# A change to a kernel

A Trainium2 kernel in raw Bass. Each change is traced through the code before it is run; then its result is given, and at the end why.

## The inputs

From the reference program:

~~~python
kernel_name = 'mk_prb_d2_jaxref_r8_d66a27'
~~~

The reference program's inputs, by name, type and shape:

~~~text
L0_attn_x: float32 [4, 1024, 128]
L0_attn_w_qkv: float32 [384, 128]
L0_attn_w_proj: float32 [128, 128]
L0_attn_b_proj: float32 [128]
L0_attn_w_dwc: float32 [128, 3]
L0_attn_b_dwc: float32 [128]
L0_ffn_W_fc: float32 [512, 128]
L0_ffn_W_proj: float32 [128, 512]
L1_attn_norm_scale: float32 [128]
L1_attn_Wq: float32 [128, 128]
L1_attn_Wk: float32 [128, 128]
L1_attn_Wv: float32 [128, 128]
L1_attn_Wo: float32 [128, 128]
L1_ffn_w_gate: float32 [352, 128]
L1_ffn_w_up: float32 [352, 128]
L1_ffn_w_down: float32 [128, 352]
~~~

## The kernel

This version passes the check below. Parts that the changes do not touch are left out, as marked.

~~~python
from contextlib import ExitStack
import numpy as np
import concourse.bass as bass
from concourse import mybir
ALU = mybir.AluOpType
ACT = mybir.ActivationFunctionType
AX_X = mybir.AxisListType.X
F32 = mybir.dt.float32
BF16 = mybir.dt.bfloat16
I32 = mybir.dt.int32
P = 128
B, T, C = 4, 1024, 128
H, D = 16, 8
TT = T // P
CT = 4
NCH = TT // CT
W = CT * P
F0 = 512
FB = F0 // P
# ... lines 20 to 26 stand in the diff
KA = 96
KM = KA + 3
EPS0 = 1e-6
EPS_LN = 1e-5
# ... lines 31 to 40 left out
        for _ in range(5):
# ... lines 42 to 57 left out
def build(nc, x, wqkvT, wp0T, bp0, wdwc, bdwc, wfcT, wpfT, nscale, wq, wk, wv, wo, wgu, wd,
          ident_d, blockones_d, headsel_d, cossin_d, strip_d, out):
    ctx = ExitStack()
    with ctx:
        def sb(name, shape, dt=F32):
            return ctx.enter_context(nc.sbuf_tensor(name, shape, dt))
        def sem(name):
            return ctx.enter_context(nc.semaphore(name))
# ... lines 66 to 77 left out
        nsc = sb("nsc", [P, 1])
        w_q = sb("w_q", [P, C])
        w_k = sb("w_k", [P, C])
        w_v = sb("w_v", [P, C])
# ... lines 82 to 89 stand in the diff
        identb = sb("identb", [P, P], BF16)
        bones = sb("bones", [P, P])
        hsel = sb("hsel", [P, H])
        cossin = sb("cossin", [P, 2, T])
        strip = sb("strip", [P, T])
        half = sb("half", [P, TT])
        x_all = sb("x_all", [P, B * TT, C])
        v_all = sb("v_all", [P, NG, TT, HG * D])
        o_all = sb("o_all", [P, NG, TT, HG * D])
        mean2 = sb("mean2", [P, B * TT])
        rs2 = sb("rs2", [P, B * TT])
        area = sb("area", [P, AREA])
        class Layout:
            def __init__(self):
                self.at = 0
            def __call__(self, shape, dt=F32):
                n = int(np.prod(shape)) * (2 if dt == BF16 else 4) // 4
                flat = area[:, self.at:self.at + n]
                self.at += n
                assert self.at <= AREA, self.at
                if dt != F32:
                    flat = flat.bitcast(dt)
                if len(shape) == 1:
                    return flat
                names = "abcd"[:len(shape)]
                return flat.rearrange(f"p ({' '.join(names)}) -> p {' '.join(names)}",
                                      **dict(zip(names[1:], shape[1:])))
        w1 = Layout()
# ... lines 118 to 137 left out
        relu = w1([FB, W])
        h0 = w1([FB, W])
# ... lines 140 to 146 left out
        xa = w1([TT, C])
        xaT = w1([T])
        rc = w1([2, W])
        rsn = w1([2, W])
# ... lines 151 to 157 stand in the diff
        probs = w2([2, HG, W])
        vg = [w2([TT, HG, 32]) for _ in range(2)]
        mx = w2([2, CT, HG])
        mres = w2([CT, HG])
        mp = w2([2, CT, 3, HG], BF16)
# ... lines 163 to 185 stand in the diff
        PD = ctx.enter_context(nc.psum_tensor("PD", [P, 512], F32))
        weights_in = sem("weights_in")
        wide_in = sem("wide_in")
        setup_v = sem("setup_v")
# ... lines 190 to 194 left out
        pool_chain = sem("pool_chain")
# ... lines 196 to 213 left out
        relu_ready = sem("relu_ready")
        h0_ready = sem("h0_ready")
# ... lines 216 to 236 left out
        stage_in = sem("stage_in")
# ... lines 238 to 243 left out
        mT_ready = sem("mT_ready")
        m_in = sem("m_in")
        scored = sem("scored")
        exp_ready = sem("exp_ready")
# ... lines 248 to 252 left out
        o_ready = sem("o_ready")
# ... lines 254 to 256 left out
        ffn_chain = sem("ffn_chain")
        xq_ready = sem("xq_ready")
        xq_turned = sem("xq_turned")
        xqT_ready = sem("xqT_ready")
        gu_ready = sem("gu_ready")
        silu_ready = sem("silu_ready")
        hb_ready = sem("hb_ready")
        hq_ready = sem("hq_ready")
        h_turned = sem("h_turned")
        hT_ready = sem("hT_ready")
        os_ready = sem("os_ready")
        os_turned = sem("os_turned")
# ... lines 269 to 278 stand in the diff
        step_w = [W - max(0, s * P - c * W) for c, s in STEPS]
        units_of, u, spent = [], 0, 0
        for k in range(NS):
            n0 = u
            while u < len(UNITS) and (k == NS - 1 or
                                      spent + (UNITS[u][0] + 1) * P <= HG * sum(step_w[:k + 1]) + P):
# ... lines 285 to 291 stand in the diff
                eng.sem_inc(held, 1)
        def phase1_over(eng):
            eng.wait_ge(v1_ready, 1 + NCH * B)
            eng.wait_ge(v1_taken, 1 + NCH * B)
            eng.wait_ge(hi_ready, NCH * B)
            eng.wait_ge(parts_ready, 1 + 2 * NCH * B)
            eng.wait_ge(rope_taken, 1 + NCH * B)
            eng.wait_ge(parts_out, 1 + 96 * NCH * B)
        def groups(eng, body):
            body(0, 0, True, False)
            with eng.Fori(0, (NG - 2) // 2) as m:
# ... lines 303 to 314 stand in the diff
                self.eng, self.s, self.base, self.n = eng, s, 0, 0
            def link(self, ins):
                self.n += 1
                ins.then_inc(self.s, 1)
                self.eng.wait_ge(self.s, self.base + self.n)
        @block.sync
        def _(sp):
            for s in from_one:
                sp.sem_inc(s, 1)
            loads = [(w_qkv, wqkvT), (w_p0, wp0T), (dwc, wdwc), (dwb, bdwc), (w_fc, wfcT),
                     (nsc, nscale), (w_q, wq), (w_k, wk), (w_v, wv), (w_o, wo),
                     (ident, ident_d), (bones, blockones_d), (hsel, headsel_d), (strip, strip_d)]
            sp.dma_start(x_all[:, 0:TT, :], x[0].rearrange("(n p) c -> p n c", p=P)).then_inc(x_in, 16)
            for dst, src in loads:
                sp.dma_start(dst[:, :], src).then_inc(weights_in, 16)
# ... lines 330 to 336 stand in the diff
                sp.wait_ge(x_in, 16 * b)
                sp.dma_start(x_all[:, TT * b:TT * (b + 1), :],
                             x[b].rearrange("(n p) c -> p n c", p=P)).then_inc(x_in, 16)
            with sp.Fori(0, B) as b:
                for c in range(NCH):
                    sp.wait_ge(parts_ready, 1 + 2 * (NCH * b + c + 1))
                    for z, scratch in ((0, qparts), (1, kparts)):
                        dst = scratch[bass.ds(b * H, H), :, c * W:(c + 1) * W]
# ... lines 345 to 348 left out
            def load_stack(n, par):
                for dst, src, moves in ((qst[par], qparts, ((0, 0, D), (D, 0, 2 * D), (3 * D, 0, 3 * D))),
                                        (kst[par], kparts, ((0, D, 2 * D), (2 * D, 2 * D, D), (3 * D, 0, 3 * D)))):
                    for row, part, rows in moves:
                        heads = src[bass.ds(n * HG, HG), part:part + rows, :]
                        sp.dma_start(dst[row:row + rows, :, :], heads.rearrange("h r t -> r h t")).then_inc(stage_in, 16)
            def load_m(n, par, c):
                sp.wait_ge(mT_ready, 2 * n + c + 1)
                sp.dma_start(qst[par][KA:KM, :, c * W:(c + 1) * W], mT[0:3 * HG, c, :]).then_inc(m_in, 16)
            sp.wait_ge(p2_const, 1)
            load_stack(0, 0)
            load_m(0, 0, 0)
            def sp_group(n, par, first, final):
                if not final:
                    if not first:
                        sp.wait_ge(scored, HG * NS * n)
                    load_stack(n + 1, 1 - par)
                load_m(n, par, 1)
# ... lines 367 to 377 stand in the diff
            mm = nc.tensor.matmul
            tr = nc.tensor.transpose
            pe.wait_ge(setup_v, 1)
            mm(PD[:, 0:C], dwb_wide[:, :], w_p0[:, :], start=True, stop=True).then_inc(setup_pe, 1)
# ... lines 382 to 388 stand in the diff
            pe.wait_ge(setup_pool, 1)
            with pe.Fori(0, B) as b:
                q = NCH * b
                for c in range(NCH):
# ... lines 393 to 460 left out
                for c in range(NCH):
# ... lines 462 to 475 left out
                    for i in range(CT):
                        t0 = (c * CT + i) * P
                        last = mm(PD[:, i * P:(i + 1) * P], xaT[:, t0:t0 + P], ws_v[:, :], start=True, stop=True)
                    last.then_inc(v1_ready, 1)
            phase1_over(pe)
# ... lines 481 to 489 stand in the diff
                    sw = min(512, w - s0)
# ... lines 491 to 496 stand in the diff
                    last = tr(PD[0:3 * HG, 0:W // 2].bitcast(BF16)[:, i * P:(i + 1) * P],
                              mp[:, c, i].rearrange("p r j -> p (r j)"), identb[:, :])
                last.then_inc(m_turned, 1)
            def probs_v(n, par, k):
                c, s = STEPS[k]
                off = max(0, s * P - c * W)
                pe.wait_ge(exp_ready, HG * (NS * n + k + 1))
# ... lines 504 to 511 left out
                              probs[:, k % 2, j, off:W], start=(s == 0), stop=(s == CT * (c + 1) - 1))
                last.then_inc(pv_done, 1)
            def turn_o(k):
                pe.wait_ge(oc_ready, k + 1)
# ... lines 516 to 609 stand in the diff
            ch = Chain(act, act_chain)
            act.wait_ge(setup_pe, 2)
            act.wait_ge(setup_pool, 1)
            nc.scalar.activation(w_gu[:, 0:6 * P].rearrange("p (a n) -> p a n", a=2), PA[:, 0:2, 0:3 * P], ACT.Copy)
            nc.scalar.activation(w_d[:, 0:2, :], PA[:, 2, 0:2 * P].rearrange("p (a n) -> p a n", a=2), ACT.Copy)
            nc.scalar.activation(w_d[0:96, 2, :], PA[0:96, 2, 2 * P:3 * P], ACT.Copy).then_inc(setup_act, 1)
            with act.Fori(0, B) as b:
                q = NCH * b
                for c in range(NCH):
                    act.wait_ge(xn_turned, 1 + q + c + 1)
                    act.wait_ge(v1_ready, 1 + q)
                    av(xnT[:, c * W:(c + 1) * W], PC[:, :], ACT.Copy).then_inc(xnT_ready, 1)
                    act.wait_ge(qk_taken, 1 + q + c + 1)
                    act.wait_ge(kv_ready, 1 + q)
                    av(v0[:, c * CT:(c + 1) * CT, 0:C], PA[:, :, 2 * C:3 * C], ACT.Copy).then_inc(v0_taken, 1)
                    for f in range(FB):
                        act.wait_ge(fc_ready, 2 * FB * b + FB * c + f + 1)
                        av(relu[:, f, :], PB[:, f % 2, :], ACT.Relu).then_inc(relu_ready, 1)
                        act.wait_ge(relu_ready, 1 + 2 * FB * b + FB * c + f + 1)
                        act.wait_ge(y_ready, 1 + q + c)
                        av(h0[:, f, :], relu[:, f, :], ACT.Square).then_inc(h0_ready, 1)
# ... lines 631 to 641 left out
                for c in range(NCH):
# ... lines 643 to 654 left out
                    av(parts[:, 1, 2, :], qkr[:, 1, :], ACT.Copy).then_inc(hi_ready, 1)
            phase1_over(act)
            def take_m(n, c):
# ... lines 658 to 660 left out
                av(mT[0:3 * HG, c, :], PD[0:3 * HG, 0:W // 2].bitcast(BF16), ACT.Copy).then_inc(mT_ready, 1)
            def take_o(n, c):
                k = 2 * n + c
                act.wait_ge(pv_done, NS * n + (CT if c == 0 else NS))
                if not (isinstance(k, int) and k == 0):
                    act.wait_ge(o_turned, k)
                av(oc[:, :], PC[:, :], ACT.Copy).then_inc(oc_ready, 1)
            take_m(0, 0)
            def act_group(n, par, first, final):
                for k, (c, s) in enumerate(STEPS):
                    off = max(0, s * P - c * W)
                    if not (first and k < 2):
                        act.wait_ge(pv_done, NS * n + k - 1)
# ... lines 674 to 712 stand in the diff
            ch = Chain(pool, pool_chain)
            nc.gpsimd.memset(half[:, :], -0.5)
            nc.gpsimd.memset(v0[:, :, C:C + 1], 1.0)
# ... lines 716 to 719 left out
            pool.wait_ge(setup_v, 3)
            ch.n = 0
            with pool.Fori(0, B) as b:
# ... lines 723 to 731 left out
                for c in range(NCH):
                    pool.wait_ge(sq_ready, q + c + 1)
                    pool.wait_ge(q_turned, 1 + q + c)
                    tt(qk[:, :, :], sq[:, :, :], qk2[:, :, :], ALU.mult).then_inc(cube_ready, 1)
# ... lines 736 to 744 left out
                for c in range(NCH):
# ... lines 746 to 758 left out
                    for z in range(2):
                        last = tt(lo[z], qkr[:, z, :], hm[:, z, :], ALU.subtract).then_inc(parts_ready, 1)
                assert ch.n == G_LINKS, ch.n
            phase1_over(pool)
            for par in range(2):
                nc.gpsimd.memset(vg[par][:, :, :, :], 0.0)
                nc.gpsimd.memset(qst[par][:, :, :], 0.0)
                nc.gpsimd.memset(kst[par][:, :, :], 0.0).then_inc(pool_chain, 1)
            pool.wait_ge(pool_chain, G_LINKS * B + 2)
            for par in range(2):
                last = nc.gpsimd.memset(vg[par][:, :, :, D:D + 1], 1.0)
            last.then_inc(pool_chain, 1)
            pool.wait_ge(pool_chain, G_LINKS * B + 3)
# ... lines 772 to 774 left out
            pool.wait_ge(p2_const, 1)
            def load_v(n, par):
                nc.gpsimd.tensor_copy(vg[par][:, :, :, 0:D],
# ... lines 778 to 783 stand in the diff
                        off = s * P - c * W
                        hold(pool, exp_ready, HG * (NS * n + k + 1))
                        pr = probs[:, k % 2, :, off:off + P]
                        nc.gpsimd.affine_select(out=pr, in_=pr, pattern=[[0, HG], [1, P]], compare_op=ALU.is_ge,
                                                fill=0.0, base=0, channel_multiplier=-1).then_inc(masked, 1)
                    if k == CT and not final:
# ... lines 790 to 804 stand in the diff
        def _(dve):
# ... lines 806 to 813 stand in the diff
                link(v.reciprocal(rscale, scale))
# ... lines 815 to 834 stand in the diff
                src = ws[:, n, :].rearrange("p (h z d) -> p h z d", z=2, d=D // 2)
                dst = ws[:, n + 1, :].rearrange("p (h z d) -> p h z d", z=2, d=D // 2)
                for z in range(2):
# ... lines 838 to 844 left out
            v.tensor_tensor(bias0[:, :], PD[:, 0:C], bp_wide[:, :], ALU.add).then_inc(setup_v, 1)
# ... lines 846 to 952 left out
            def split_m(n, c):
# ... lines 954 to 958 left out
                v.tensor_scalar(mp[:, c, :, 0, :], m, -1.0, None, ALU.mult).then_inc(split_chain, 1)
                dve.wait_ge(split_chain, k + 1)
                v.scalar_tensor_tensor(mres[:, :, :], m, -1.0, mp[:, c, :, 0, :], ALU.mult, ALU.subtract).then_inc(split_chain, 1)
# ... lines 962 to 964 left out
                v.tensor_tensor(mp[:, c, :, 2, :], mres[:, :, :], mp[:, c, :, 1, :], ALU.subtract).then_inc(m_split, 1)
            def norm_o(n, c):
                k = 2 * n + c
                dve.wait_ge(o_turned, k + 1)
                po = PD[:, :].rearrange("p (i j e) -> p i j e", i=CT, j=HG)
                v.reciprocal(ro[:, :, :], po[:, :, :, D]).then_inc(ro_ready, 1)
                dve.wait_ge(ro_ready, k + 1)
# ... lines 972 to 1032 stand in the diff
    a = {k: np.asarray(v) for k, v in inputs.items()}
    f = np.float32
    gu = np.zeros((6 * P, C), f)
    gu[0:I1] = a["L1_ffn_w_gate"]
    gu[I1:2 * I1] = a["L1_ffn_w_up"]
    ident = np.eye(P, dtype=f)
# ... lines 1039 to 1047 left out
    data = [
        a["L0_attn_x"], a["L0_attn_w_qkv"].T, a["L0_attn_w_proj"].T, a["L0_attn_b_proj"][None, :],
        a["L0_attn_w_dwc"], a["L0_attn_b_dwc"][:, None], a["L0_ffn_W_fc"].T, a["L0_ffn_W_proj"].T,
        a["L1_attn_norm_scale"][:, None], a["L1_attn_Wq"], a["L1_attn_Wk"], a["L1_attn_Wv"], a["L1_attn_Wo"],
        gu, a["L1_ffn_w_down"], ident, blockones, headsel, cossin, strip,
    ]
# ... lines 1054 to 1062 left out
~~~

## The check

Each version is built for the chip and then run in the instruction-level simulator with its race detector on. The run must end, and the outputs must be finite and agree with the reference within bounds. A version can fail by a data race, a semaphore race, a deadlock, NaN or inf, wrong values, a read of memory that it has not written, or a refusal by the build. The simulator fills memory that was never written with NaN and refuses most reads of bytes that still belong to an earlier tile.

## Change 1, to the kernel above

~~~diff
--- before.py
+++ after.py
@@ -20,7 +20,12 @@
 I1 = 352
 I1P = 384
 IB = I1P // P
+IH = I1 // 2
 BLK = 16
+FT = 2
+XB = FT * C // BLK
+HB = FT * I1 // BLK
+NBW = 6 * P // BLK + I1 // BLK
 HG = 4
 G = H // HG
 NG = B * G
@@ -82,8 +87,8 @@
         w_o = sb("w_o", [P, C])
         ws = sb("ws", [P, 4, C])
         ws_v = sb("ws_v", [P, C])
-        wblk = sb("wblk", [P, 70, BLK])
-        wblkq = sb("wblkq", [P, 70, BLK])
+        wblk = sb("wblk", [P, NBW, BLK])
+        wblkq = sb("wblkq", [P, NBW, BLK])
         w_gu = sb("w_gu", [P, 6 * P])
         w_d = sb("w_d", [P, IB, C])
         ident = sb("ident", [P, P])
@@ -151,7 +156,6 @@
         qkr = w1([2, W])
         hm = w1([2, W])
         parts = w1([2, 3, W], BF16)
-        p1_area = w1.at
         w2 = Layout()
         qst = [w2([HG, T], BF16) for _ in range(2)]
         kst = [w2([HG, T], BF16) for _ in range(2)]
@@ -163,23 +167,25 @@
         mT = w2([2, W], BF16)
         oc = w2([W])
         ro = w2([CT, HG])
-        w3 = Layout()
-        w3.at = w2.at
-        xf = w3([CT, C])
-        xq = w3([CT, C])
-        fy = w3([CT, I1P])
-        fe = w3([CT, I1P])
-        xqT = w3([W])
-        sg = w3([2, I1])
-        hb = w3([CT, I1])
-        hq = w3([CT, I1P])
-        hT = w3([2, IB, P])
-        oS = w3([CT, G, HG * D])
-        oT = w3([W])
-        xo = w3([CT, C])
-        fa = w3([CT * I1 // BLK])
-        fs = w3([CT * I1 // BLK])
-        fr = w3([CT * I1 // BLK])
+        xf = w2([FT, C])
+        xq = w2([FT, C])
+        fy = w2([FT * C])
+        fe = w2([FT * C])
+        xqT = w2([FT * P])
+        gub = w2([2, FT, I1])
+        sg = w2([FT, I1])
+        hb = w2([FT, I1])
+        hy = w2([FT * I1])
+        he = w2([FT * I1])
+        hq = w2([FT, I1P])
+        hT = w2([FT, IB, P])
+        fax, fsx, frx = w2([XB]), w2([XB]), w2([XB])
+        fah, fsh, frh = w2([HB]), w2([HB]), w2([HB])
+        oS = [w2([CT, G, HG * D]) for _ in range(2)]
+        oT = [w2([W]) for _ in range(2)]
+        xo = [w2([CT, C]) for _ in range(2)]
+        def blocks(flat, nb):
+            return flat.rearrange("p (k e) -> p k e", k=nb)
         PA = ctx.enter_context(nc.psum_tensor("PA", [P, 4, 512], F32))
         PB = ctx.enter_context(nc.psum_tensor("PB", [P, 2, 512], F32))
         PC = ctx.enter_context(nc.psum_tensor("PC", [P, 512], F32))
@@ -269,10 +275,16 @@
         oT_ready = sem("oT_ready")
         down_ready = sem("down_ready")
         xo_ready = sem("xo_ready")
-        out_done = sem("out_done")
+        gu_taken = sem("gu_taken")
+        x2_ready = sem("x2_ready")
+        xr_ready = sem("xr_ready")
+        hr_ready = sem("hr_ready")
+        out_done = [sem("out_done_even"), sem("out_done_odd")]
         p3_const = sem("p3_const")
+        V_LINKS, G_LINKS = 30, 4
         NK = B * NCH
-        FFN_LINKS = 17
+        FFN_LINKS = 13
+        POOL_LINKS = G_LINKS * B + 3
         STEPS = [(c, s) for c in range(NCH) for s in range(CT * (c + 1))]
         NS = len(STEPS)
         UNITS = [(tb, j) for tb in range(TT) for j in range(HG)]
@@ -285,7 +297,8 @@
                 spent += (UNITS[u][0] + 1) * P
                 u += 1
             units_of.append(range(n0, u))
-        M1_STEP, O1_STEP, O0_STEP, M0_STEP = 1, 2, 6, 7
+        M1_STEP, O1_STEP, O0_STEP, M0_STEP, H_STEP = 1, 2, 6, 7, 10
+        HV_STEP, HQ_STEP, XV_STEP, XQ_STEP = 8, 9, 9, 10
         def hold(eng, s, value):
             eng.wait_ge(s, value)
             if not isinstance(value, int):
@@ -303,12 +316,10 @@
                 body(2 * m + 1, 1, False, False)
                 body(2 * m + 2, 0, False, False)
             body(NG - 1, 1, False, True)
-        V_LINKS, G_LINKS = 30, 4
         from_one = [v1_taken, xaT_ready, qT0_ready, qk_taken, v0_taken, rope_taken, cnt_ready, x1_ready,
                     v1_ready, kv_ready, y_ready, cube_ready, num_ready, proj_ready, parts_out, q_turned,
                     k5_ready, rope_added, xn_turned, ao_turned, xa_turned, ao_ready, aoT_ready, parts_ready,
-                    relu_ready, h0_ready, oT_ready, hb_ready, xo_ready, hT_ready, down_ready, os_turned,
-                    hq_ready, xq_ready, xq_turned, h_turned, out_done]
+                    relu_ready, h0_ready, oT_ready, xo_ready, os_turned, out_done[0], out_done[1]]
         block = ctx.enter_context(nc.Block())
         class Chain:
             def __init__(self, eng, s):
@@ -330,7 +341,7 @@
             sp.dma_start(w_pf[:, :, :], wpfT.rearrange("(b p) c -> p b c", p=P)).then_inc(weights_in, 16)
             sp.dma_start(wblk[:, 0:48, :].rearrange("p (b k) e -> p b (k e)", b=6),
                          wgu.rearrange("(b p) k -> p b k", p=P)).then_inc(weights_in, 16)
-            sp.dma_start(wblk[:, 48:70, :].rearrange("p k e -> p (k e)"), wd).then_inc(weights_in, 16)
+            sp.dma_start(wblk[:, 48:NBW, :].rearrange("p k e -> p (k e)"), wd).then_inc(weights_in, 16)
             sp.dma_start(cossin[:, :, :], cossin_d).then_inc(weights_in, 16)
             sp.dma_start(bp_wide[:, :], bp0.broadcast_to([P, C])).then_inc(weights_in, 16)
             for b in range(1, B):
@@ -367,11 +378,14 @@
                 if not final:
                     load_m(n + 1, 1 - par, 0)
             groups(sp, sp_group)
-            with sp.Fori(0, NK) as k:
-                sp.wait_ge(xo_ready, 1 + k + 1)
-                sp.dma_start(out.rearrange("b (k i p) c -> p (b k) i c", p=P, i=CT)[:, bass.ds(k, 1), :, :],
-                             xo[:, :, :]).then_inc(out_done, 16)
-            sp.wait_ge(out_done, 1 + 16 * NK)
+            with sp.Fori(0, NK // 2) as h:
+                for z in range(2):
+                    k = 2 * h + z
+                    sp.wait_ge(xo_ready, k + 1)
+                    sp.dma_start(out.rearrange("b (k i p) c -> p (b k) i c", p=P, i=CT)[:, bass.ds(k, 1), :, :],
+                                 xo[z][:, :, :]).then_inc(out_done[z], 16)
+            for z in range(2):
+                sp.wait_ge(out_done[z], 1 + 8 * NK)
         N_WEIGHTS = 16 * 19
         @block.tensor
         def _(pe):
@@ -382,7 +396,7 @@
             pe.wait_ge(setup_v, 2)
             for n in range(9):
                 last = tr(PA[:, n // 3, (n % 3) * P:(n % 3 + 1) * P] if n < 8 else PA[0:96, 2, 2 * P:3 * P],
-                          wblkq[:, 8 * n:min(8 * n + 8, 70), :].rearrange("p k e -> p (k e)"), ident[:, :])
+                          wblkq[:, 8 * n:min(8 * n + 8, NBW), :].rearrange("p k e -> p (k e)"), ident[:, :])
             last.then_inc(setup_pe, 1)
             pe.wait_ge(setup_v, 3)
             pe.wait_ge(setup_act, 1)
@@ -481,9 +495,7 @@
             def score_max(n, par, u):
                 tb, j = UNITS[u]
                 done = 32 * n + u
-                if isinstance(done, int) and done < 2:
-                    pass
-                else:
+                if not (isinstance(done, int) and done < 2):
                     pe.wait_ge(max_taken, done - 1)
                 w = (tb + 1) * P
                 for s0 in range(0, w, 512):
@@ -491,6 +503,14 @@
                     last = mm(PA[:, 2 * (u % 2) + s0 // 512, 0:sw], qst[par][0:KA, j, tb * P:(tb + 1) * P],
                               kst[par][0:KA, j, s0:s0 + sw], start=True, stop=True)
                 last.then_inc(max_scored, 1)
+            def score(n, par, k, j):
+                c, s = STEPS[k]
+                off = max(0, s * P - c * W)
+                e = HG * (NS * n + k) + j
+                if not (isinstance(e, int) and e < 2):
+                    pe.wait_ge(exp_ready, e - 1)
+                mm(PB[:, j % 2, off:W], kst[par][0:KM, j, s * P:(s + 1) * P],
+                   qst[par][0:KM, j, c * W + off:(c + 1) * W], start=True, stop=True).then_inc(scored, 1)
             def turn_m(n, c):
                 pe.wait_ge(m_split, 2 * n + c + 1)
                 for i in range(CT):
@@ -516,94 +536,106 @@
                 for i in range(CT):
                     last = tr(PD[:, i * P:(i + 1) * P], oc[:, i * P:(i + 1) * P], ident[:, :])
                 last.then_inc(o_turned, 1)
+            def turn_xq(n):
+                pe.wait_ge(xq_ready, n + 1)
+                for i in range(FT):
+                    last = tr(PD[:, i * P:(i + 1) * P], xq[:, i, :], ident[:, :])
+                last.then_inc(xq_turned, 1)
+            def gate_up(n, u):
+                i, z = u // 2, u % 2
+                for g in range(2):
+                    last = mm(PD[:, g * IH:(g + 1) * IH], xqT[:, i * P:(i + 1) * P],
+                              w_gu[:, g * I1 + z * IH:g * I1 + (z + 1) * IH], start=True, stop=True)
+                last.then_inc(gu_ready, 1)
+            def turn_h(n, i):
+                pe.wait_ge(hq_ready, n + 1)
+                for m in range(IB):
+                    last = tr(PD[:, m * P:(m + 1) * P], hq[:, i, m * P:(m + 1) * P], ident[:, :])
+                last.then_inc(h_turned, 1)
+            def down(n):
+                pe.wait_ge(hT_ready, FT * (n + 1))
+                for i in range(FT):
+                    for m in range(IB):
+                        last = mm(PD[:, i * P:(i + 1) * P], hT[:, i, m, :], w_d[:, m, :],
+                                  start=(m == 0), stop=(m == IB - 1))
+                last.then_inc(down_ready, 1)
             pe.wait_ge(stage_in, 96)
             for u in range(len(UNITS)):
                 score_max(0, 0, u)
                 if u == 19:
                     turn_m(0, 0)
             def pe_group(n, par, first, final):
-                if not final:
-                    nxt = n + 1
                 for k, (c, s) in enumerate(STEPS):
                     if s == 0:
                         pe.wait_ge(m_in, 16 * (2 * n + c + 1))
-                    off = max(0, s * P - c * W)
+                    if not final and k == 0:
+                        pe.wait_ge(stage_in, 96 * (n + 2))
+                    units = () if final else units_of[k]
                     for j in range(HG):
-                        e = HG * (NS * n + k) + j
-                        if not (isinstance(e, int) and e < 2):
-                            pe.wait_ge(exp_ready, e - 1)
-                        mm(PB[:, j % 2, off:W], kst[par][0:KM, j, s * P:(s + 1) * P],
-                           qst[par][0:KM, j, c * W + off:(c + 1) * W], start=True, stop=True).then_inc(scored, 1)
-                    if not final:
-                        if k == 0:
-                            pe.wait_ge(stage_in, 96 * (n + 2))
-                        for u in units_of[k]:
-                            score_max(nxt, 1 - par, u)
+                        score(n, par, k, j)
+                        for u in units[len(units) * j // HG:len(units) * (j + 1) // HG]:
+                            score_max(n + 1, 1 - par, u)
+                    if k == 0:
+                        if not first:
+                            down(n - 1)
+                            pe.wait_ge(x2_ready, n)
+                        turn_xq(n)
+                    if k == M1_STEP:
+                        pe.wait_ge(xqT_ready, n + 1)
+                        turn_m(n, 1)
+                    if k == O1_STEP:
+                        pe.wait_ge(mT_ready, 2 * n + 2)
+                        if not first:
+                            turn_o(2 * n - 1)
+                            pe.wait_ge(o_ready, 2 * n)
+                    if O1_STEP <= k < O1_STEP + 4:
+                        u = k - O1_STEP
+                        if u > 0:
+                            pe.wait_ge(gu_taken, 4 * n + u)
+                        gate_up(n, u)
+                    if k == O0_STEP:
+                        pe.wait_ge(gu_taken, 4 * n + 4)
+                        turn_o(2 * n)
+                    if k == M0_STEP and not final:
+                        pe.wait_ge(o_ready, 2 * n + 1)
+                        turn_m(n + 1, 0)
+                    if k == H_STEP:
+                        if final:
+                            pe.wait_ge(o_ready, 2 * n + 1)
+                        else:
+                            pe.wait_ge(mT_ready, 2 * n + 3)
+                        turn_h(n, 0)
+                    if k == H_STEP + 1:
+                        pe.wait_ge(hT_ready, FT * n + 1)
+                        turn_h(n, 1)
                     if k > 0:
                         probs_v(n, par, k - 1)
                     elif not first:
                         probs_v(n - 1, 1 - par, NS - 1)
-                    if k == M1_STEP:
-                        if not first:
-                            pe.wait_ge(o_ready, 2 * n - 1)
-                        turn_m(n, 1)
-                    if k == O1_STEP and not first:
-                        pe.wait_ge(mT_ready, 2 * n + 2)
-                        turn_o(2 * n - 1)
-                    if k == O0_STEP:
-                        pe.wait_ge(mT_ready, 2 * n + 2)
-                        if not first:
-                            pe.wait_ge(o_ready, 2 * n)
-                        turn_o(2 * n)
-                    if k == M0_STEP and not final:
-                        pe.wait_ge(o_ready, 2 * n + 1)
-                        turn_m(n + 1, 0)
                 if final:
                     probs_v(n, par, NS - 1)
-                    pe.wait_ge(o_ready, 2 * n + 1)
+                    down(n)
+                    pe.wait_ge(x2_ready, n + 1)
                     turn_o(2 * n + 1)
             groups(pe, pe_group)
-            def down(k, i):
-                pe.wait_ge(hT_ready, 1 + CT * k + i + 1)
-                for m in range(IB):
-                    mm(PD[:, i * P:(i + 1) * P], hT[:, i % 2, m, :], w_d[:, m, :], start=(m == 0), stop=False)
-                mm(PD[:, i * P:(i + 1) * P], oT[:, i * P:(i + 1) * P], w_o[:, :],
-                   start=False, stop=True).then_inc(down_ready, 1)
             pe.wait_ge(o_ready, NCH * NG)
-            pe.wait_ge(p3_const, 1)
-            with pe.Fori(0, NK) as k:
-                pe.wait_ge(xq_ready, 1 + k + 1)
-                pe.wait_ge(oT_ready, 1 + k)
-                for i in range(CT):
-                    last = tr(PC[:, i * P:(i + 1) * P], xq[:, i, :], ident[:, :])
-                last.then_inc(xq_turned, 1)
-                pe.wait_ge(xqT_ready, k + 1)
-                for i in range(CT):
-                    if i < 2:
-                        pe.wait_ge(hb_ready, 1 + CT * k)
-                    else:
-                        pe.wait_ge(hb_ready, 1 + CT * k + i - 1)
-                    mm(PA[:, 2 * (i % 2), 0:I1], xqT[:, i * P:(i + 1) * P], w_gu[:, 0:I1], start=True, stop=True)
-                    mm(PA[:, 2 * (i % 2) + 1, 0:I1], xqT[:, i * P:(i + 1) * P], w_gu[:, I1:2 * I1],
-                       start=True, stop=True).then_inc(gu_ready, 1)
-                pe.wait_ge(os_ready, k + 1)
-                for i in range(CT):
-                    last = tr(PC[:, i * P:(i + 1) * P], oS[:, i, :, :].rearrange("p g e -> p (g e)"), ident[:, :])
-                last.then_inc(os_turned, 1)
-                pe.wait_ge(oT_ready, 1 + k + 1)
-                pe.wait_ge(hq_ready, 1 + k + 1)
-                pe.wait_ge(xo_ready, 1 + k)
-                for i in range(CT):
-                    if i < 2:
-                        pe.wait_ge(hT_ready, 1 + CT * k)
-                    else:
-                        pe.wait_ge(hT_ready, 1 + CT * k + i - 1)
-                    for m in range(IB):
-                        last = tr(PB[:, i % 2, m * P:(m + 1) * P], hq[:, i, m * P:(m + 1) * P], ident[:, :])
-                    last.then_inc(h_turned, 1)
-                    if i > 0:
-                        down(k, i - 1)
-                down(k, CT - 1)
+            with pe.Fori(0, NK // 2) as h:
+                for z in range(2):
+                    k = 2 * h + z
+                    pe.wait_ge(os_ready, k + 1)
+                    pe.wait_ge(oT_ready, 1 + 2 * h)
+                    for i in range(CT):
+                        last = tr(PB[:, z, i * P:(i + 1) * P], oS[z][:, i, :, :].rearrange("p g e -> p (g e)"),
+                                  ident[:, :])
+                    last.then_inc(os_turned, 1)
+                for z in range(2):
+                    k = 2 * h + z
+                    pe.wait_ge(oT_ready, 1 + k + 1)
+                    pe.wait_ge(xo_ready, 1 + 2 * h)
+                    for i in range(CT):
+                        last = mm(PA[:, z, i * P:(i + 1) * P], oT[z][:, i * P:(i + 1) * P], w_o[:, :],
+                                  start=True, stop=True)
+                    last.then_inc(down_ready, 1)
         @block.scalar
         def _(act):
             av = nc.scalar.activation
@@ -674,39 +706,43 @@
                     for j in range(HG):
                         act.wait_ge(scored, HG * (NS * n + k) + j + 1)
                         av(probs[:, k % 2, j, off:W], PB[:, j % 2, off:W], ACT.Exp).then_inc(exp_ready, 1)
-                    if k == 0 and not first:
-                        take_o(n - 1, 1)
+                    if k == 0:
+                        act.wait_ge(xq_turned, n + 1)
+                        av(xqT[:, :], PD[:, 0:FT * P], ACT.Copy).then_inc(xqT_ready, 1)
+                        if not first:
+                            take_o(n - 1, 1)
                     if k == CT:
                         take_o(n, 0)
                     if k == M1_STEP:
                         take_m(n, 1)
+                    if O1_STEP <= k < O1_STEP + 4:
+                        u = k - O1_STEP
+                        act.wait_ge(gu_ready, 4 * n + u + 1)
+                        if u == 0 and not first:
+                            act.wait_ge(hb_ready, n)
+                        av(gub[:, :, u // 2, (u % 2) * IH:(u % 2 + 1) * IH],
+                           PD[:, 0:2 * IH].rearrange("p (g e) -> p g e", g=2), ACT.Copy).then_inc(gu_taken, 1)
+                    if k == O1_STEP + 4:
+                        act.wait_ge(gu_taken, 4 * n + 4)
+                        av(sg[:, :, :], gub[:, 0, :, :], ACT.Silu).then_inc(silu_ready, 1)
                     if k == M0_STEP and not final:
                         take_m(n + 1, 0)
+                    if k >= H_STEP:
+                        i = k - H_STEP
+                        act.wait_ge(h_turned, FT * n + i + 1)
+                        if not first:
+                            act.wait_ge(down_ready, n)
+                        av(hT[:, i, :, :], PD[:, 0:I1P].rearrange("p (m n) -> p m n", m=IB),
+                           ACT.Copy).then_inc(hT_ready, 1)
                 if final:
                     take_o(n, 1)
             groups(act, act_group)
-            act.wait_ge(o_ready, NCH * NG)
-            with act.Fori(0, NK) as k:
-                act.wait_ge(xq_turned, 1 + k + 1)
-                av(xqT[:, :], PC[:, :], ACT.Copy).then_inc(xqT_ready, 1)
-                for i in range(CT):
-                    act.wait_ge(gu_ready, CT * k + i + 1)
-                    if i < 2:
-                        act.wait_ge(hb_ready, 1 + CT * k)
-                    else:
-                        act.wait_ge(hb_ready, 1 + CT * k + i - 1)
-                    av(sg[:, i % 2, :], PA[:, 2 * (i % 2), 0:I1], ACT.Silu).then_inc(silu_ready, 1)
-                act.wait_ge(os_turned, 1 + k + 1)
-                act.wait_ge(down_ready, 1 + CT * k)
-                av(oT[:, :], PC[:, :], ACT.Copy).then_inc(oT_ready, 1)
-                for i in range(CT):
-                    act.wait_ge(h_turned, 1 + CT * k + i + 1)
-                    if i < 2:
-                        act.wait_ge(down_ready, 1 + CT * k)
-                    else:
-                        act.wait_ge(down_ready, 1 + CT * k + i - 1)
-                    av(hT[:, i % 2, :, :], PB[:, i % 2, 0:I1P].rearrange("p (m n) -> p m n", m=IB),
-                       ACT.Copy).then_inc(hT_ready, 1)
+            with act.Fori(0, NK // 2) as h:
+                for z in range(2):
+                    k = 2 * h + z
+                    act.wait_ge(os_turned, 1 + k + 1)
+                    act.wait_ge(down_ready, NG + 2 * h)
+                    av(oT[z][:, :], PB[:, z, :], ACT.Copy).then_inc(oT_ready, 1)
         @block.gpsimd
         def _(pool):
             tt = nc.gpsimd.tensor_tensor
@@ -778,6 +814,28 @@
                                       v_all[:, bass.ds(n, 1), :, :].rearrange("p o b (j d) -> p (o b) j d", d=D)
                                       ).then_inc(vg_ready, 1)
             load_v(0, 0)
+            nc.gpsimd.memset(hq[:, :, I1:I1P], 0.0).then_inc(p3_const, 1)
+            def fp4_end(y, e, dst, scale):
+                nc.gpsimd.tensor_tensor(y, y, e, ALU.subtract).then_inc(pool_chain, 1)
+                return lambda: nc.gpsimd.tensor_tensor(dst, y, scale, ALU.mult)
+            def end_x(n):
+                pool.wait_ge(xr_ready, n + 1)
+                last = fp4_end(blocks(fy, XB), blocks(fe, XB), xq.rearrange("p i (k e) -> p (i k) e", e=BLK),
+                               fsx[:, :].unsqueeze(2).to_broadcast([P, XB, BLK]))
+                pool.wait_ge(pool_chain, POOL_LINKS + 2 * n + 1)
+                if not (isinstance(n, int) and n == 0):
+                    pool.wait_ge(xq_turned, n)
+                last().then_inc(xq_ready, 1)
+            def end_h(n):
+                pool.wait_ge(hr_ready, n + 1)
+                last = fp4_end(blocks(hy, HB), blocks(he, HB),
+                               hq[:, :, 0:I1].rearrange("p i (k e) -> p i k e", e=BLK),
+                               fsh[:, :].rearrange("p (i k) -> p i k", i=FT).unsqueeze(3)
+                               .to_broadcast([P, FT, HB // FT, BLK]))
+                pool.wait_ge(pool_chain, POOL_LINKS + 2 * n + 2)
+                if not (isinstance(n, int) and n == 0):
+                    pool.wait_ge(h_turned, FT * n)
+                last().then_inc(hq_ready, 1)
             def pool_group(n, par, first, final):
                 for k, (c, s) in enumerate(STEPS):
                     if s >= CT * c:
@@ -790,15 +848,24 @@
                         if not first:
                             pool.wait_ge(pv_done, NS * n)
                         load_v(n + 1, 1 - par)
+                    if k == O1_STEP + 5:
+                        pool.wait_ge(silu_ready, n + 1)
+                        if not first:
+                            pool.wait_ge(hr_ready, n)
+                        nc.gpsimd.tensor_tensor(hb[:, :, :], sg[:, :, :], gub[:, 1, :, :],
+                                                ALU.mult).then_inc(hb_ready, 1)
+                    if k == HQ_STEP:
+                        end_h(n)
+                    if k == XQ_STEP and not final:
+                        end_x(n + 1)
+            end_x(0)
             groups(pool, pool_group)
-            nc.gpsimd.memset(hq[:, :, I1:I1P], 0.0).then_inc(p3_const, 1)
             pool.wait_ge(o_ready, NCH * NG)
-            with pool.Fori(0, NK // NCH) as b:
-                for c in range(NCH):
-                    k = NCH * b + c
-                    pool.wait_ge(os_turned, 1 + k)
+            with pool.Fori(0, NK // 2) as b:
+                for c in range(NCH):
+                    pool.wait_ge(os_turned, 1 + 2 * b)
                     for g in range(G):
-                        last = nc.gpsimd.tensor_copy(oS[:, :, g, :], o_all[:, bass.ds(G * b + g, 1),
+                        last = nc.gpsimd.tensor_copy(oS[c][:, :, g, :], o_all[:, bass.ds(G * b + g, 1),
                                                      c * CT:(c + 1) * CT, :].rearrange("p o i e -> p (o i) e"))
                     last.then_inc(os_ready, 1)
         @block.vector
@@ -806,8 +873,7 @@
             v = nc.vector
             ch = Chain(dve, dve_chain)
             link = ch.link
-            def fp4(src, dst, dims, amax, scale, rscale, y, e, link):
-                nb = int(np.prod(dims))
+            def fp4_start(src, nb, amax, scale, rscale, y, e, link):
                 bc = lambda a: a.unsqueeze(2).to_broadcast([P, nb, BLK])
                 link(v.tensor_reduce(amax, src, AX_X, ALU.max, apply_absolute_value=True))
                 link(v.tensor_scalar(scale, amax, 1.0 / 6.0, 1e-12, ALU.mult, ALU.max))
@@ -815,20 +881,18 @@
                 link(v.scalar_tensor_tensor(y, src, SHRINK, bc(rscale), ALU.mult, ALU.mult))
                 link(v.tensor_scalar(e.bitcast(I32), y.bitcast(I32), EXPONENT, None, ALU.bitwise_and))
                 link(v.tensor_scalar(e, e, 1.0, ROUND, ALU.max, ALU.mult))
-                link(v.tensor_tensor(y, y, e, ALU.add))
-                link(v.tensor_tensor(y, y, e, ALU.subtract))
-                if len(dims) == 1:
-                    return v.tensor_tensor(dst, y, bc(scale), ALU.mult)
-                two = lambda a: a.rearrange("p (i k) e -> p i k e", i=dims[0])
-                return v.tensor_tensor(dst, two(y), two(bc(scale)), ALU.mult)
+                return v.tensor_tensor(y, y, e, ALU.add)
             dve.wait_ge(weights_in, N_WEIGHTS)
             v.memset(dwb_wide[:, :], 0.0)
             link(v.tensor_copy(identb[:, :], ident[:, :]))
             v.tensor_scalar(dwb_wide[:, :], dwb_wide[:, :], dwb[:, 0:1], None, ALU.add).then_inc(setup_v, 1)
-            fp4(wblk[:, :, :], wblkq[:, :, :], [70], relu[:, 0, 0:70], relu[:, 0, 128:198], relu[:, 0, 256:326],
-                h0[:, :, :].rearrange("p f w -> p (f w)")[:, 0:70 * BLK].rearrange("p (k e) -> p k e", e=BLK),
-                relu[:, :, :].rearrange("p f w -> p (f w)")[:, 512:512 + 70 * BLK].rearrange("p (k e) -> p k e", e=BLK),
-                link).then_inc(setup_v, 1)
+            yw = h0.rearrange("p f w -> p (f w)")[:, 0:NBW * BLK].rearrange("p (k e) -> p k e", e=BLK)
+            ew = relu.rearrange("p f w -> p (f w)")[:, W:W + NBW * BLK].rearrange("p (k e) -> p k e", e=BLK)
+            link(fp4_start(wblk[:, :, :], NBW, relu[:, 0, 0:NBW], relu[:, 0, P:P + NBW],
+                           relu[:, 0, 2 * P:2 * P + NBW], yw, ew, link))
+            link(v.tensor_tensor(yw, yw, ew, ALU.subtract))
+            v.tensor_tensor(wblkq[:, :, :], yw, relu[:, 0, P:P + NBW].unsqueeze(2).to_broadcast([P, NBW, BLK]),
+                            ALU.mult).then_inc(setup_v, 1)
             link(v.tensor_scalar(ws[:, 0, :], w_q[:, :], nsc[:, 0:1], D ** -0.5, ALU.mult, ALU.mult))
             link(v.tensor_scalar(ws[:, 2, :], w_k[:, :], nsc[:, 0:1], None, ALU.mult))
             for n in (0, 2):
@@ -972,61 +1036,65 @@
                 v.tensor_tensor(o_all[:, bass.ds(n, 1), c * CT:(c + 1) * CT, :]
                                 .rearrange("p o i (j d) -> p (o i) j d", d=D), po[:, :, :, 0:D],
                                 ro[:, :, :].unsqueeze(3).to_broadcast([P, CT, HG, D]), ALU.mult).then_inc(o_ready, 1)
+            fch = Chain(dve, ffn_chain)
+            def fp4_x(n):
+                fch.base, fch.n = FFN_LINKS * n, 0
+                tiles = x_all[:, bass.ds(FT * n, FT), :]
+                if not (isinstance(n, int) and n == 0):
+                    dve.wait_ge(xq_ready, n)
+                for i in range(FT):
+                    last = v.tensor_scalar(xf[:, i, :], x_all[:, bass.ds(FT * n + i, 1), :].rearrange("p o c -> p (o c)"),
+                                           mean2[:, bass.ds(FT * n + i, 1)], rs2[:, bass.ds(FT * n + i, 1)],
+                                           ALU.subtract, ALU.mult)
+                fch.link(last)
+                fp4_start(xf.rearrange("p i (k e) -> p (i k) e", e=BLK), XB, fax[:, :], fsx[:, :], frx[:, :],
+                          blocks(fy, XB), blocks(fe, XB), fch.link).then_inc(xr_ready, 1)
+            def fp4_h(n):
+                fch.base, fch.n = FFN_LINKS * n, XL
+                dve.wait_ge(hb_ready, n + 1)
+                if not (isinstance(n, int) and n == 0):
+                    dve.wait_ge(hq_ready, n)
+                fp4_start(blocks(hb.rearrange("p i c -> p (i c)"), HB), HB, fah[:, :], fsh[:, :], frh[:, :],
+                          blocks(hy, HB), blocks(he, HB), fch.link).then_inc(hr_ready, 1)
+                assert fch.n == FFN_LINKS, fch.n
+            fp4_x(0)
+            XL = fch.n
             for u in range(len(UNITS)):
                 row_max(0, u)
                 if u in (15, 31):
                     split_m(0, u // 16)
+            def add_ffn(n):
+                dve.wait_ge(down_ready, n + 1)
+                tiles = x_all[:, bass.ds(FT * n, FT), :]
+                v.tensor_tensor(tiles, PD[:, 0:FT * P].rearrange("p (i c) -> p i c", i=FT), tiles,
+                                ALU.add).then_inc(x2_ready, 1)
             def dve_group(n, par, first, final):
                 for k in range(NS):
                     for u in (() if final else units_of[k]):
                         row_max(n + 1, u)
                         if u in (15, 31):
                             split_m(n + 1, u // 16)
+                    if k == 0 and not first:
+                        add_ffn(n - 1)
                     if k == O1_STEP and not first:
                         norm_o(n - 1, 1)
                     if k == O0_STEP:
                         norm_o(n, 0)
+                    if k == HV_STEP:
+                        fp4_h(n)
+                    if k == XV_STEP and not final:
+                        fp4_x(n + 1)
                 if final:
+                    add_ffn(n)
                     norm_o(n, 1)
             groups(dve, dve_group)
-            dve.wait_ge(p3_const, 1)
-            fch = Chain(dve, ffn_chain)
-            with dve.Fori(0, NK) as k:
-                fch.base, fch.n = FFN_LINKS * k, 0
-                dve.wait_ge(xq_ready, 1 + k)
-                for i in range(CT):
-                    last = v.tensor_scalar(xf[:, i, :], x_all[:, bass.ds(CT * k + i, 1), :].rearrange("p o c -> p (o c)"),
-                                           mean2[:, bass.ds(CT * k + i, 1)], rs2[:, bass.ds(CT * k + i, 1)],
-                                           ALU.subtract, ALU.mult)
-                fch.link(last)
-                dve.wait_ge(xq_turned, 1 + k)
-                nb = CT * C // BLK
-                blocks = lambda a, n: a.rearrange("p (k e) -> p k e", e=BLK)
-                flat = lambda a: a.rearrange("p i c -> p (i c)")
-                ybuf, ebuf = flat(fy[:, :, :]), flat(fe[:, :, :])
-                fp4(flat(xf[:, :, :]).rearrange("p (k e) -> p k e", e=BLK),
-                    flat(xq[:, :, :]).rearrange("p (k e) -> p k e", e=BLK), [nb], fa[:, 0:nb], fs[:, 0:nb], fr[:, 0:nb],
-                    ybuf[:, 0:nb * BLK].rearrange("p (k e) -> p k e", e=BLK),
-                    ebuf[:, 0:nb * BLK].rearrange("p (k e) -> p k e", e=BLK), fch.link).then_inc(xq_ready, 1)
-                dve.wait_ge(hq_ready, 1 + k)
-                for i in range(CT):
-                    dve.wait_ge(silu_ready, CT * k + i + 1)
-                    v.tensor_tensor(hb[:, i, :], PA[:, 2 * (i % 2) + 1, 0:I1], sg[:, i % 2, :],
-                                    ALU.mult).then_inc(hb_ready, 1)
-                dve.wait_ge(hb_ready, 1 + CT * (k + 1))
-                dve.wait_ge(xq_ready, 1 + k + 1)
-                dve.wait_ge(h_turned, 1 + CT * k)
-                nb = CT * I1 // BLK
-                fp4(flat(hb[:, :, :]).rearrange("p (k e) -> p k e", e=BLK),
-                    hq[:, :, 0:I1].rearrange("p i (k e) -> p i k e", e=BLK), [CT, I1 // BLK],
-                    fa[:, 0:nb], fs[:, 0:nb], fr[:, 0:nb],
-                    ybuf[:, 0:nb * BLK].rearrange("p (k e) -> p k e", e=BLK),
-                    ebuf[:, 0:nb * BLK].rearrange("p (k e) -> p k e", e=BLK), fch.link).then_inc(hq_ready, 1)
-                dve.wait_ge(down_ready, 1 + CT * (k + 1))
-                dve.wait_ge(out_done, 1 + 16 * k)
-                v.tensor_tensor(xo[:, :, :], PD[:, :].rearrange("p (i c) -> p i c", i=CT),
-                                x_all[:, bass.ds(CT * k, CT), :], ALU.add).then_inc(xo_ready, 1)
-            assert fch.n == FFN_LINKS, fch.n
+            with dve.Fori(0, NK // 2) as h:
+                for z in range(2):
+                    k = 2 * h + z
+                    dve.wait_ge(down_ready, NG + k + 1)
+                    dve.wait_ge(out_done[z], 1 + 16 * h)
+                    v.tensor_tensor(xo[z][:, :, :], PA[:, z, :].rearrange("p (i c) -> p i c", i=CT),
+                                    x_all[:, bass.ds(CT * k, CT), :], ALU.add).then_inc(xo_ready, 1)
 def kernel(**inputs):
     import concourse.bacc as bacc
     from concourse.bass_utils import run_bass_kernel_spmd
~~~

### Trace

**Step 1. Hunks in order.**
- Constants: IH=176, FT=2, XB=16, HB=44, NBW=48+22=70. wblk and wblkq are sized by NBW.
- Layout: w3 is gone and its tiles move into w2. There are pairs of oS, oT and xo, plus new gub, hy, he and fax..frh.
- Semaphores: new gu_taken, x2_ready, xr_ready and hr_ready; out_done becomes a pair. FFN_LINKS=13, POOL_LINKS=G_LINKS*B+3. from_one is shortened.
- sync: the output loop runs over h and z with a new wait on xo_ready.
- PE: score, turn_xq, gate_up, turn_h and down go into the groups, all but score through PD. Phase 3 uses PB and PA.
- ACT: copies out of PD to xqT, gub and hT, and Silu. Phase 3 fills oT[z].
- Pool: end_x, end_h, the hb product, and the oS[c] copies.
- DVE: fp4_start, fp4_x, fp4_h, add_ffn, and a phase 3 add into xo[z].

**Step 2. Space and names.** In 4-byte words, w2 up to ro is 4096+4096+4096+2048+32+16+48+512+512+16 = 15472. The old w3 tail adds 10824, giving 26296. The new tail is 1280 (xf..xqT) +1408+704+704+704+704+768+768+48+132+3072 = 10292, giving 25764. That is smaller than before, so the Layout assertion holds. p1_area has no printed user left.

**Step 3. Setup quantisation.** fp4_start ends with the add, and the caller links it. The subtract is linked, and the multiply increments setup_v. The slices P:P+70 and 2P:2P+70 equal the old 128:198 and 256:326. The values are the same.

**Step 4. DVE chain counts.** fp4_x links xf once, then six times inside fp4_start, so XL=7. fp4_h adds six more, making 13 = FFN_LINKS. Trips: fp4_x(0) takes 1..7, fp4_h(0) takes 8..13, and fp4_x(1) has base 13 and takes 14..20. The last is fp4_h(15), with base 195, up to 208. The counts agree.

**Step 5. Pool chain counts.** The printed memsets bring pool_chain to G_LINKS*B+3. end_x(0) waits POOL_LINKS+1, end_h(0) at k=9 waits +2, and end_x(1) at k=10 waits +3 = 2*1+1. Lines 772 to 774 are left out; the printed counts are consistent.

**Step 6. Does anything overwrite PD early?** NS=12.
- Group 0, k=0: turn_xq(0) follows turn_m(0,0). `pe.wait_ge(m_in, 16 * (2 * n + c + 1))` needs 16, and load_m first waits mT_ready 1, so ACT has read PD.
- k=1 waits xqT_ready. k=2 waits mT_ready 2n+2 and, after turn_o, o_ready 2n. gate_up 1..3 wait gu_taken 4n+u.
- k=6 waits gu_taken 4n+4. k=7 waits o_ready 2n+1. k=10 waits mT_ready 2n+3 (3 for n=0). k=11 waits hT_ready 2n+1.
- The next k=0: down waits hT_ready 2n, then x2_ready n guards turn_xq.
- Final group: k=10 waits o_ready 31, then down, then x2_ready 16, then turn_o.

Each reader of the bank has finished before the next PE write.

**Step 7. Can the group waits form a cycle?** Middle group n, k=0: ACT waits xq_turned n+1. PE reaches that after down(n-1), whose hT came from ACT in group n-1, and after add_ffn(n-1), which DVE runs once the k=0 units are reduced. PE issued those units earlier.
- k=4: ACT take_o(n,0) waits pv_done 12n+4. PE issues it after gate_up 2, which needs only gu_taken 4n+2 from ACT k=3.
- k=10: PE turn_h waits hq_ready n+1. Pool k=9 needs hr_ready from DVE k=8, which needs hb from Pool k=7, which needs Silu from ACT k=6. All lie behind PE step 9.
- Moving the stage_in wait ahead of the k=0 scores leans on load_stack, which waits scored 48n, the earlier groups only.

No cycle appears.

**Step 8. Reuse of the FFN buffers.** xq is guarded by xq_turned n, fy/fe/fsx by xq_ready n, hy/he by hq_ready n, gub and sg by hb_ready n, hb by hr_ready n, hT by down_ready n, and hq by h_turned 2n. The p3_const waits are gone. The hq pad memset precedes end_h on Pool. The Trainium skill's GPSIMD page says each core begins its next share only after finishing the last, and that completion joins all eight cores, so hq_ready covers the pad as well.

**Step 9. Phase 3 on PE, ACT, Pool and DVE.** down_ready starts at 0 and reaches NG=16 after the groups. ACT at h waits 16+2h, and DVE waits 16+k+1. PB[z] reuse waits oT_ready 1+2h, PA[z] reuse waits xo_ready 1+2h, and oS[c] reuse waits os_turned 1+2b. The x_all sum from add_ffn reaches the DVE add through PE, which waited on x2_ready 16. These all count from 1 where from_one says so.

**Step 10. The output DMA.** Does `sp.wait_ge(xo_ready, k + 1)` use the same base? The new from_one still lists `xo_ready`, and `for s in from_one: sp.sem_inc(s, 1)` raises it to 1 at the start. DVE increments it once per k. After tile 0 it is 2, and after tile 7 it is 9. The removed line waited `1 + k + 1`.
- k=0: SP waits xo_ready ≥ 1, which the start increment already meets. SP leaves its last group after load_m(15, 1, 1), which needs mT_ready 32, early in group 15. It then issues the DMA from xo[0], while DVE writes xo[0] only after down_ready 17.
- k=1: the wait ≥ 2 is met by the write of xo[0]. xo[1] is not covered.
- k=2: the wait ≥ 3 is met by the write of xo[1]; xo[0] for h=1 waits for out_done[0] ≥ 17. That is the old DMA's completion, which does not order the new DMA after the new write.
- k=7: the wait ≥ 8 is met by tile 6, so xo[1] is one trip behind.

**Step 11. Could another wait order it?** For h=0 DVE waits `out_done[z], 1 + 16 * h` = 1, already met by from_one, so the write does not wait for the DMA either. SP has no other wait between groups and this loop. The DMA read of xo[0] and the DVE write of xo[0] are unordered both ways. The final out_done waits want 1+64 per parity and are reached, so the program ends.

**Step 12. Which symptom comes first?** The early read takes whatever lies at words 24740 to 25251 of area. Whether phase 1 wrote those bytes depends on w1 lines that are left out. If it did, the bytes are stale and finite; otherwise they are NaN. The missing order exists in both cases and on every schedule.

**Step 13. Weighing.** The in-group PD sharing, the counts and the space hold up. The one fault is the sync wait that is one short against a semaphore starting at 1. A data race on xo between the output DMA and the DVE add is the forecast, with a NaN or never-written read as second choice and wrong values behind it.

Verdict before the run: it fails with a data race (chance of passing: 3 in 100).

### Result

The version read memory that it had not written, or went out of bounds.

~~~text
RuntimeError: Attempt to read data for sbuf tensor area (id: 39) accessed memory that's uninitialized
~~~

## Trying a fix

Step 10 found the fault, and step 12 its form: `sp.wait_ge(xo_ready, k + 1)` lets the first output DMA read `xo[0]`, words 24740 to 25251 of `area`, the tensor named by the message (id 39), before DVE writes it. The cut-down message names no instruction, so the link is likely.

~~~diff
--- before.py
+++ after.py
@@ -382,5 +382,5 @@
                 for z in range(2):
                     k = 2 * h + z
-                    sp.wait_ge(xo_ready, k + 1)
+                    sp.wait_ge(xo_ready, 1 + k + 1)
                     sp.dma_start(out.rearrange("b (k i p) c -> p (b k) i c", p=P, i=CT)[:, bass.ds(k, 1), :, :],
                                  xo[z][:, :, :]).then_inc(out_done[z], 16)
~~~

With the start value counted, tile k waits for DVE's add number k + 1, so `xo[z]` is written before its DMA reads it. The last wait is 9, which 1 + 8 increments reach, and DVE's reuse of `xo[z]` at trip h then follows a DMA ordered after the earlier add. No space total changes. The remaining risk is a second fault hidden behind the early read, in the shared `PD` bank or the unwaited `p3_const` memset; the printed waits appear to cover both. Chance of passing: 88 in 100.

The patched version passed the check.

The run confirms the one-line patch, though the patched version was not run on a chip. It cures the fault: each output DMA now waits for the add that fills its own `xo[z]`. That the `xo[0]` DMA made the failing read was only called likely; the pass bears it out, since nothing else changed. The paired tiles stay, and only the early start of a DMA is given up. No other printed place needs mending.

## Why change 1 failed

The rule comes from the code: a wait on a semaphore in `from_one` must add the starting count of 1 to the increments it needs. Before the change, `sp.wait_ge(xo_ready, 1 + k + 1)` did so, and that one wait protected the DMA's read.

A chip would be harmed too. The Trainium skill's DMA page puts semaphore waits on the issuing sequencer before dispatch, and at k=0 this one holds nothing back. Tile 0 would be sent from bytes not yet computed, and later tiles could be sent one write too early (not run).

The trace in hindsight. Step 10 found the defect and its counts recompute correctly. Step 13 chose the wrong symptom. Step 12 wrote "The missing order exists in both cases and on every schedule", which is true, and step 13 turned that into a race forecast, although steps 10 and 12 had already put the read before the first write. The first access to the `xo` tile is therefore a read, and an uninitialised-read check can stop there before the DVE write that would form the race pair.

The early order favoured a never-written read, but the printed part alone could not prove it, because phase 1 tiles share `area` and their full extent is not printed. The message supplies that fact, and the pass of the patched version, which differs in that wait alone, ties it to this DMA. The space totals 15472, 25764 and 26296, the 7 + 6 = 13 chain links and the PD hand-overs recount as stated. The trace named no second fault, and the run showed none.

To carry over. When a consumer loop's wait is rewritten, add the semaphore's starting increment to the first trip's threshold. If the wait is already met, check whether the consumer reads before the first write of those bytes, writes by earlier tiles that share `area` included, as that decides between a never-written read and a race report.
